# A change to a kernel

A Trainium2 kernel in raw Bass. Each change is traced through the code before it is run; then its result is given, and at the end why.

## The inputs

From the reference program:

~~~python
kernel_name = 'mk_macaron_d1_jaxref_r8_023bc1'
_drawn_inputs = setup_inputs
def setup_inputs(seed: int=0):
    np.random.seed(seed)
    _w = jnp.asarray
    def _L0_attn_setup():
        import jax, jax.numpy as jnp
        import numpy as np
        KEY_DIM = 16
        key = jax.random.key(seed)
        k1, k2, k3, k4, k5 = jax.random.split(key, 5)
        B, N, D, H, KD, VD = (2, 256, 128, 16, 16, 64)
        return {'x': jax.random.normal(k1, (B, N, D), dtype=jnp.float32), 'query_proj': jax.random.normal(k2, (H, KD, D), dtype=jnp.float32) * 0.02, 'key_proj': jax.random.normal(k3, (H, KD, D), dtype=jnp.float32) * 0.02, 'value_proj': jax.random.normal(k4, (H, VD, D), dtype=jnp.float32) * 0.02, 'output_proj': jax.random.normal(k5, (D, H, VD), dtype=jnp.float32) * 0.02}
    _L0_attn_in = _L0_attn_setup()
    def _L0_ffn_setup():
        import jax, jax.numpy as jnp
        import numpy as np
        NS, L, H = (8, 256, 128)
        M, E, K = (512, 8, 2)
        EPS = 1e-09
        key = jax.random.key(seed)
        ks = jax.random.split(key, 5)
        s = 0.02
        return {'x': jax.random.normal(ks[0], (NS, L, H), jnp.float32), 'Wr': jax.random.normal(ks[1], (H, E), jnp.float32) * s, 'br': jnp.zeros((E,), jnp.float32), 'W1': jax.random.normal(ks[2], (E, H, M), jnp.float32) * s, 'b1': jnp.zeros((E, M), jnp.float32), 'W2': jax.random.normal(ks[3], (E, M, H), jnp.float32) * s, 'b2': jnp.zeros((E, H), jnp.float32)}
    _L0_ffn_in = _L0_ffn_setup()
    _d = {'L0_attn_x': _L0_attn_in['x'], 'L0_attn_query_proj': _L0_attn_in['query_proj'], 'L0_attn_key_proj': _L0_attn_in['key_proj'], 'L0_attn_value_proj': _L0_attn_in['value_proj'], 'L0_attn_output_proj': _L0_attn_in['output_proj'], 'L0_ffn_Wr': _L0_ffn_in['Wr'], 'L0_ffn_br': _L0_ffn_in['br'], 'L0_ffn_W1': _L0_ffn_in['W1'], 'L0_ffn_b1': _L0_ffn_in['b1'], 'L0_ffn_W2': _L0_ffn_in['W2'], 'L0_ffn_b2': _L0_ffn_in['b2']}
    _x0 = _d['L0_attn_x']
    _d['L0_attn_x'] = jax.random.normal(jax.random.fold_in(jax.random.key(seed), 1), (2, 1024, 128), dtype=_x0.dtype)
    del _x0
    return _d
def setup_inputs(seed=0):
    import zlib
    import numpy as np
    out = dict(_drawn_inputs(seed))
    spreads = {'L0_ffn_br': (0.0, 0.1), 'L0_ffn_b1': (0.0, 0.469), 'L0_ffn_b2': (0.0, 0.1)}
    factors = {'L0_attn_query_proj': 8.0,
     'L0_attn_key_proj': 8.0,
     'L0_attn_value_proj': 8.0,
     'L0_attn_output_proj': 8.0}
    for name, (base, spread) in spreads.items():
        noise = np.random.default_rng([zlib.crc32(name.encode()), seed]).standard_normal(out[name].shape)
        drawn = base * np.exp(spread * noise) if base else spread * noise
        out[name] = jnp.asarray(drawn.astype(out[name].dtype))
    for name, factor in factors.items():
        out[name] = (out[name] * factor).astype(out[name].dtype)
    return out
~~~

## The kernel

This version passes the check below. Parts that the changes do not touch are left out, as marked.

~~~python
import concourse.bass as bass
from concourse import mybir
from contextlib import ExitStack
F32 = mybir.dt.float32
F32R = mybir.dt.float32r
ALU = mybir.AluOpType
ACT = mybir.ActivationFunctionType
AX = mybir.AxisListType
P = 128
D = 128
B, N = 2, 1024
TOK = B * N
NT = TOK // P
GR = TOK // 512
TPG = NT // GR
E, M = 8, 512
MC = M // P
H, KD, VD = 16, 16, 64
MT = N // P
NP = H // 2
PAIRS = B * NP
# ... lines 22 to 27 stand in the diff
C_ID, C_PRI = 0, P
C_W = P + E
def macaron_kernel(nc, x, cst, wqk, wv, wo, wr, br, w1, b1, w2, b2, out):
    ctx = ExitStack()
    with ctx:
        def sem(name):
            return ctx.enter_context(nc.semaphore(name))
        def sb(name, shape, dt, stack=ctx):
            return stack.enter_context(nc.sbuf_tensor(name, shape, dt))
        ps = ctx.enter_context(nc.psum_tensor("ps", [P, 8 * 512], F32))
        def bank(b, n=1):
            return ps[:, b * 512:(b + n) * 512]
        xt = sb("xt", [P, NT, D], F32)
        xhi = sb("xhi", [P, TOK], F32R)
        xlo = sb("xlo", [P, TOK], F32R)
# ... lines 43 to 50 left out
        mhalf = sb("mhalf", [P, TPG], F32)
        warm = sb("warm", [P, TPG], F32)
# ... lines 53 to 55 left out
        b2_sb = sb("b2_sb", [P, E], F32)
# ... lines 57 to 63 left out
        gb = sb("gb", [P, 2, TOK], F32, ffn)
        acc = sb("acc", [P, TOK], F32, ffn)
        ysc = sb("ysc", [P, 2, 512], F32, ffn)
# ... lines 67 to 82 left out
        V = sb("V", [P, NT, H * VD], F32, att)
        early = ExitStack()
        first_oT = sb("first_oT", [P, N], F32, early)
        sthi = sb("sthi", [P, 4, 512], F32R, early)
        stlo = sb("stlo", [P, 4, 512], F32R, early)
        wqkhi = sb("wqkhi", [P, 4 * P], F32R, early)
        wqklo = sb("wqklo", [P, 4 * P], F32R, early)
        wvhi = sb("wvhi", [P, H * VD], F32R, early)
        wvlo = sb("wvlo", [P, H * VD], F32R, early)
# ... lines 92 to 94 left out
        qs = sb("qs", [P, 2, N], F32R, att)
        ks = sb("ks", [P, 2, N], F32R, att)
# ... lines 97 to 100 left out
        rsum = sb("rsum", [P, 2 * VRING], F32, att)
        raw = ExitStack()
        wqkraw = sb("wqkraw", [P, 4 * P], F32, raw)
        wvraw = sb("wvraw", [P, H * VD], F32, raw)
# ... lines 105 to 117 stand in the diff
                self.k, self.src = k, src
                self.back = sem(f"n{k}_back")
                self.res = sem(f"n{k}_res")
                self.st = sem(f"n{k}_st")
# ... lines 122 to 127 left out
                self.hi = sem(f"n{k}_hi")
                self.lo = sem(f"n{k}_lo")
        norms = [Norm(0, None), Norm(1, acc), Norm(2, None), Norm(3, acc)]
        Y_BANKS = (4, 6, 7, 5)
# ... lines 132 to 138 stand in the diff
            for t in range(TPG):
                at = (g * TPG + t) * P
                last = nc.tensor.transpose(bank(back_bank(n, g))[:, t * P:(t + 1) * P], n.src[:, at:at + P], ident)
            last.then_inc(n.back, 1)
        def residual_dve(dve, n, g):
            dve.wait_ge(n.back, g - 1 if n.k == 2 else g + 1)
            xg = xt[:, g * TPG:(g + 1) * TPG, :]
            nc.vector.tensor_tensor(xg, xg, bank(back_bank(n, g)).rearrange("p (t d) -> p t d", d=D),
                                    ALU.add).then_inc(n.res, 1)
# ... lines 148 to 158 stand in the diff
        def high_act(act, n, g):
            cols = slice(g * 512, (g + 1) * 512)
            act.wait_ge(n.fwd, g + 1)
            if n.k != 1:
                nc.scalar.activation(xf[:, cols], bank(forward_bank(n, g)), ACT.Copy).then_inc(n.x32, 1)
            nc.scalar.activation(xhi[:, cols], bank(forward_bank(n, g)), ACT.Copy).then_inc(n.hi, 1)
        def rstd_pool(pool, n, g):
            r = rstd[:, g * TPG:(g + 1) * TPG]
            pool.wait_ge(n.mv, g + 1)
            nc.gpsimd.tensor_scalar(r, mv[:, g * TPG:(g + 1) * TPG, 1], LN_EPS, None, ALU.add).then_inc(n.eps, 1)
            pool.wait_ge(n.eps, g + 1)
            nc.gpsimd.tensor_tensor(r, r, mhalf[:, :], ALU.pow).then_inc(n.rstd, 1)
        def statistics_dve(dve, n, g):
            if n.k == 0:
                dve.wait_ge(s_x[g], 16)
            elif n.k == 2 and g < 2:
                dve.wait_ge(s_res, TPG * (g + 1))
            else:
                dve.wait_ge(n.res, g - 1 if n.k == 2 else g + 1)
            for t in range(g * TPG, (g + 1) * TPG):
                last = nc.vector.bn_stats(stats[:, t, :], xt[:, t, :])
            last.then_inc(n.st, 1)
            dve.wait_ge(n.st, g + 1)
            for t in range(g * TPG, (g + 1) * TPG):
                last = nc.vector.bn_aggr(mv[:, t, :], stats[:, t, :])
            last.then_inc(n.mv, 1)
        def scaled_dve(dve, n, g):
            dve.wait_ge(n.rstd, g + 1)
            if g >= 2:
                dve.wait_ge(n.fwd, g - 1)
            for t in range(TPG):
                a = g * TPG + t
                last = nc.vector.tensor_scalar(xn[:, g % 2, t, :], xt[:, a, :], mv[:, a, 0:1], rstd[:, a:a + 1],
                                               ALU.subtract, ALU.mult)
            last.then_inc(n.xn, 1)
        def low_dve(dve, n, g):
            cols = slice(g * 512, (g + 1) * 512)
            dve.wait_ge(n.hi, g + 1)
            nc.vector.tensor_tensor(xlo[:, cols], bank(forward_bank(n, g)), xhi[:, cols].bitcast(F32),
                                    ALU.subtract).then_inc(n.lo, 1)
        class Ffn:
            def __init__(self, f, n, after):
# ... lines 201 to 211 left out
                self.wready = sem(f"f{f}_wready")
                self.h = sem(f"f{f}_h")
                self.gelu = sem(f"f{f}_gelu")
                self.hi = sem(f"f{f}_hi")
# ... lines 216 to 221 stand in the diff
                self.b1 = [sem(f"f{f}_b1{u}") for u in range(2)]
        ffns = [Ffn(0, norms[0], norms[1]), Ffn(1, norms[2], norms[3])]
        Y0 = A0 = 2
        S0 = L0 = 4
        SKEW = 3
        ACT_HI = 2
        def load_expert(q, F, e, u):
            q.dma_start(w1raw[:, u, :], w1[bass.ds(e, 1), :, :].rearrange("a p n -> (a p) n")).then_inc(F.w[u], 16)
            q.dma_start(w2raw[:, u, :], w2[bass.ds(e, 1), :, :].rearrange("a p n -> (a p) n")).then_inc(F.w[u], 16)
        def load_gates(q, F, e, u):
            src = gd[F.f].rearrange("a b -> (a b)").rearrange("(e n) -> e n", e=E)[bass.ds(e, 1), :]
            q.dma_start(gb[:, u, :], src.broadcast_to([P, TOK])).then_inc(F.gb[u], 16)
        def load_bias(q, F, e, u):
            q.dma_start(b1_sb[:, u, :], b1[bass.ds(e, 1), :, :].rearrange("a p n -> (a p) n")).then_inc(F.b1[u], 16)
# ... lines 236 to 245 left out
        def high_weights(F, u):
            nc.scalar.activation(w1hi[:, u, :], w1raw[:, u, :], ACT.Copy)
            nc.scalar.activation(w2hi[:, u, :], w2raw[:, u, :], ACT.Copy).then_inc(F.whi, 1)
# ... lines 249 to 251 left out
                                    ALU.subtract).then_inc(F.wready, 1)
        def ffn_sync(sp, F):
            sp.wait_ge(F.gTs, 1)
            sp.dma_start(gd[F.f], gT[:, :]).then_inc(F.gd, 16)
# ... lines 256 to 270 stand in the diff
                body(i)
            last(E // 2 - 1)
        def next_expert(i, s):
            return s % GR == 0 and not (isinstance(i, int) and i == E // 2 - 1 and s >= GR)
        def logits_pe(pe, F, g):
            pe.wait_ge(F.n.x32, g + 1)
            for t in range(g * TPG, (g + 1) * TPG):
                last = nc.tensor.matmul(bank(5)[:, t * E:(t + 1) * E], xf[:, t * P:(t + 1) * P], wr_sb[:, :],
                                        start=True, stop=True)
            last.then_inc(F.logit, 1)
        def ffn_pe(pe, F, outproj):
            n = F.n
            def hidden(i, s):
                u, tt = (s // GR) % 2, s % GR
                if tt == 0:
                    pe.wait_ge(F.wready, i * 2 + (s // GR + 1))
                if isinstance(i, int) and i == 0 and s < GR:
                    pe.wait_ge(n.lo, tt + 1)
                for mc in range(MC):
                    if not (isinstance(i, int) and i == 0 and s == 0):
                        pe.wait_ge(F.lo, i * 32 + (4 * s + mc - 3 + L0))
                    w = slice(mc * P, (mc + 1) * P)
                    cols = slice(tt * 512, (tt + 1) * 512)
                    nc.tensor.matmul(bank(mc), w1lo[:, u, w], xhi[:, cols], start=True, stop=False)
                    nc.tensor.matmul(bank(mc), w1hi[:, u, w], xlo[:, cols], start=False, stop=False)
                    nc.tensor.matmul(bank(mc), w1hi[:, u, w], xhi[:, cols], start=False, stop=True).then_inc(F.h, 1)
            def output(i, s):
                u = s // GR
                pe.wait_ge(F.scaled, i * 8 + (s + S0 - 3))
                y = bank(Y_BANKS[s % 4])
                for mc in range(MC):
                    pe.wait_ge(F.lo, i * 32 + (4 * s + mc + 1 + L0))
# ... lines 303 to 307 left out
            def first():
# ... lines 309 to 315 left out
                if outproj:
                    pe.wait_ge(n.res, 1)
# ... lines 318 to 320 left out
                if outproj:
                    pe.wait_ge(n.res, 2)
# ... lines 323 to 332 left out
                nc.tensor.transpose(bank(5)[:, P:2 * P], gte[:, :, :].rearrange("p e t -> p (e t)"),
# ... lines 334 to 340 left out
                for s in range(2 * GR):
                    hidden(i, s + 1)
                    output(i, s)
# ... lines 344 to 353 stand in the diff
            n = F.n
            def front(i, s):
                u = s // GR % 2
                if s % GR == 0:
                    act.wait_ge(F.b1[u], i * 16 + (s // (2 * GR) + 1) * 16)
                for mc in range(MC):
                    act.wait_ge(F.h, i * 32 + (4 * s + mc + 1))
                    if mc == ACT_HI:
                        act.wait_ge(F.y, i * 8 + (s + Y0 - 1))
                    if mc >= ACT_HI:
                        nc.scalar.activation(hhi[:, s % 2, mc, :], bank(mc), ACT.Gelu, bias=b1_sb[:, u, mc:mc + 1])
                    nc.scalar.activation(bank(mc), bank(mc), ACT.Gelu,
                                         bias=b1_sb[:, u, mc:mc + 1]).then_inc(F.gelu, 1)
            def back(i, s):
                if s % GR == 0:
                    u = (s // GR + 1) % 2
                    act.wait_ge(F.y, i * 8 + (s + Y0))
                    act.wait_ge(F.w[u], (i + (s // GR + 1) // 2) * 32 + 32)
                    high_weights(F, u)
            def first():
# ... lines 374 to 382 left out
                nc.scalar.activation(ex[:, :, :], pr[:, :, :], ACT.Exp).then_inc(F.ex, 1)
# ... lines 384 to 392 left out
            def last(i):
                for s in range(2 * GR - 1):
                    front(i, s + 1)
                    if s == 0:
                        back(i, s)
            ffn_units(act, first, body, last)
        def ffn_pool(pool, F):
            def add(i, s):
                tt = s % GR
                pool.wait_ge(F.scaled, i * 8 + (s + 1 + S0))
                a = acc[:, tt * 512:(tt + 1) * 512]
                nc.gpsimd.tensor_tensor(a, a, ysc[:, s % 2, :], ALU.add).then_inc(F.acc, 1)
            def weights(i, s):
# ... lines 406 to 417 stand in the diff
                    att_weights_pool(pool)
            def body(i):
                for s in range(2 * GR):
                    add(i, s)
                    weights(i, s)
            def last(i):
                for s in range(2 * GR):
                    add(i, s)
                    if s == 5 and F.after.k == 1:
                        rstd_pool(pool, F.after, 0)
            ffn_units(pool, first, body, last)
        def marks_dve(dve, F):
            nc.vector.memset(mark[:, 0 + 4 * F.f:1 + 4 * F.f], 0.0).then_inc(F.scaled, S0)
            nc.vector.memset(mark[:, 1 + 4 * F.f:2 + 4 * F.f], 0.0).then_inc(F.acc, A0)
            nc.vector.memset(mark[:, 2 + 4 * F.f:3 + 4 * F.f], 0.0).then_inc(F.y, Y0)
            nc.vector.memset(mark[:, 3 + 4 * F.f:4 + 4 * F.f], 0.0).then_inc(F.lo, L0)
        def ffn_dve(dve, F):
            n = F.n
            def router():
# ... lines 437 to 500 left out
                nc.vector.scalar_tensor_tensor(gte[:, :, :].rearrange("p e t -> p t e"), gw[:, :, :], 0.5,
                                               over(col[:, 0, :]), ALU.mult, ALU.mult).then_inc(F.g, 1)
            def chunks(i, s, part, gates=iter(()), links=0):
                for mc in part:
                    dve.wait_ge(F.gelu, i * 32 + (4 * s + mc + 1))
                    if mc < ACT_HI:
                        nc.vector.tensor_copy(hhi[:, s % 2, mc, :], bank(mc)).then_inc(F.hi, 1)
                        for _ in range(links):
                            next(gates, None)
                        dve.wait_ge(F.hi, i * 8 * ACT_HI + (ACT_HI * s + mc + 1))
                    nc.vector.tensor_tensor(hlo[:, s % 2, mc, :], bank(mc), hhi[:, s % 2, mc, :].bitcast(F32),
                                            ALU.subtract).then_inc(F.lo, 1)
                    for _ in range(links):
                        next(gates, None)
            def front(i, s, gates=iter(()), links=0):
                dve.wait_ge(F.y, i * 8 + (s + Y0 - 1))
# ... lines 517 to 532 stand in the diff
                if n.k == 0:
                    statistics_dve(dve, n, 0)
                    statistics_dve(dve, n, 1)
                    scaled_dve(dve, n, 0)
                    statistics_dve(dve, n, 2)
                    scaled_dve(dve, n, 1)
                    low_dve(dve, n, 0)
                    statistics_dve(dve, n, 3)
                    low_dve(dve, n, 1)
                    scaled_dve(dve, n, 2)
                    scaled_dve(dve, n, 3)
# ... lines 544 to 546 left out
                else:
# ... lines 548 to 553 left out
                    front(0, 0)
                    scaled_dve(dve, n, 2)
                    residual_dve(dve, n, 3)
                    statistics_dve(dve, n, 3)
                    low_dve(dve, n, 2)
                    scaled_dve(dve, n, 3)
                front(0, 1)
                low_dve(dve, n, 3)
                gates = router()
                for _ in range(3):
                    next(gates)
                front(0, 2, gates, 2)
# ... lines 566 to 576 stand in the diff
                    front(i, s + SKEW)
                    back(i, s)
            def last(i):
                m = F.after
                front(i, 3)
                back(i, 0)
                front(i, 4)
                back(i, 1)
# ... lines 585 to 610 stand in the diff
        s_whi = sem("s_whi")
        s_wlo = sem("s_wlo")
        s_qk = sem("s_qk")
        s_qkhi = sem("s_qkhi")
        s_qklo = sem("s_qklo")
# ... lines 616 to 621 stand in the diff
        s_max = sem("s_max")
        s_exp = sem("s_exp")
        s_rs = sem("s_rs")
        s_vs = sem("s_vs")
        s_av = [sem(f"s_av{half}") for half in range(2)]
# ... lines 627 to 636 stand in the diff
            return k * MT
        def last_step(k):
            return k * MT + MT - 1
        def att_weights_sync(sp):
            sp.dma_start(wqkraw[:, :], wqk).then_inc(s_wqk, 16)
            sp.dma_start(wvraw[:, :], wv).then_inc(s_wv, 16)
            sp.dma_start(wo_sb[:, :, :], wo.rearrange("(p hh) v d -> (hh v) p d", hh=2)).then_inc(s_wo, 16)
        def att_weights_act(act):
            act.wait_ge(s_wqk, 16)
            nc.scalar.activation(wqkhi[:, :], wqkraw[:, :], ACT.Copy).then_inc(s_whi, 1)
            act.wait_ge(s_wv, 16)
            nc.scalar.activation(wvhi[:, :], wvraw[:, :], ACT.Copy).then_inc(s_whi, 1)
        def att_weights_pool(pool):
# ... lines 650 to 652 left out
            nc.gpsimd.tensor_tensor(wvlo[:, :], wvraw[:, :], wvhi[:, :].bitcast(F32), ALU.subtract).then_inc(s_wlo, 1)
        def att_sync(sp):
            def load_pair(k):
# ... lines 656 to 686 stand in the diff
                if k == NP:
                    first_weights_sync(sp, ffns[1])
        def att_pe(pe):
# ... lines 690 to 728 stand in the diff
                    for u in heads:
                        t, x = divmod(u, 2)
                        k, m = divmod(t, MT)
                        if half == 0 and m == 0 and x == 0:
                            pe.wait_ge(s_pair[k % 2], 16 * PAIR_DMAS * (k // 2 + 1))
                        if half == 0 and u >= SLOTS:
                            pe.wait_ge(s_max, u - SLOTS + 1)
                        rows = slice(x * 64, (x + 1) * 64)
                        last = nc.tensor.matmul(bank(slot_bank(u) + half), ks[rows, k % 2, m * P:(m + 1) * P],
                                                qs[rows, k % 2, half * 512:(half + 1) * 512], start=True, stop=True)
                        if half == 1:
                            last.then_inc(s_s, 1)
            def products(t, half):
# ... lines 742 to 744 left out
                if m == 0 and k > 0:
                    pe.wait_ge(s_o[half], k)
                if half == 1 and m == 0 and k >= NP:
                    pe.wait_ge(s_res, k - NP + 1)
                for x in range(2):
                    last = nc.tensor.matmul(bank(6 + half)[x * VD:(x + 1) * VD, :], vs[:, t % VRING, x * VD:(x + 1) * VD],
                                            ef[:, (2 * t + x) % ERING, half * 512:(half + 1) * 512],
                                            start=(m == 0), stop=(m == MT - 1))
                last.then_inc(s_av[half], 1)
            def outproj(b, j, o):
                for p in range(NP):
# ... lines 756 to 764 stand in the diff
                k, m = divmod(t, MT)
                if m == 0 and k >= NP:
                    pe.wait_ge(s_o[0], k)
                    pe.wait_ge(s_o[1], k)
                    outproj(0, k - NP, bank(7)[:, 0:D]).then_inc(s_op, 1)
# ... lines 770 to 772 left out
            def outproj_group(g):
                for tt in range(TPG):
                    last = outproj(1, (g - 2) * TPG + tt, bank(back_bank(norms[2], g))[:, tt * D:(tt + 1) * D])
# ... lines 776 to 797 stand in the diff
                nc.scalar.activation(ef[:, c, :], ef[:, c, :], ACT.Exp, scale=-1.0, bias=nmax[:, c:c + 1],
                                     accum_out=esum[:, c:c + 1]).then_inc(s_exp, 1)
            def second_half(k):
# ... lines 801 to 832 stand in the diff
                if u >= ERING:
                    dve.wait_ge(s_av[1], (u - ERING) // 2 + 1)
                nc.vector.tensor_scalar(ef[:, c, :], bank(slot_bank(u), 2), -1.0, None, ALU.mult, ALU.min,
# ... lines 836 to 838 left out
                dve.wait_ge(s_exp, 2 * t + 2)
                nc.vector.reciprocal(rsum[:, r:r + 2], esum[:, c:c + 2]).then_inc(s_rs, 1)
            def first_half(k):
# ... lines 842 to 848 stand in the diff
                dve.wait_ge(s_op, j + 1)
# ... lines 850 to 855 stand in the diff
                    if u == 2 * last_step(k) + 5:
                        first_half(k)
                    if k >= NP - 1 and u == 2 * first_step(k + 1) + 6:
                        residual(k - NP + 1)
            statistics_dve(dve, norms[2], 0)
            inverses(STEPS - 1)
            statistics_dve(dve, norms[2], 1)
            first_half(PAIRS - 1)
        def att_pool(pool):
            for t in range(STEPS):
                if t == first_step(NP + 4):
                    first_weights_pool(pool, ffns[1])
# ... lines 868 to 873 left out
                nc.gpsimd.tensor_tensor(vs[:, t % VRING, :].rearrange("q (h v) -> q h v", h=2),
                                        V[:, b * MT + m, p * 2 * VD:(p + 1) * 2 * VD].rearrange("q (h v) -> q h v", h=2),
                                        rsum[:, r:r + 2].unsqueeze(2).broadcast_to([P, 2, VD]),
                                        ALU.mult).then_inc(s_vs, 1)
        block = ctx.enter_context(nc.Block())
        @block.sync
        def _(sp):
            def load_x(g):
                sp.dma_start(xt[:, g * TPG:(g + 1) * TPG, :], x_v[g]).then_inc(s_x[g], 16)
# ... lines 883 to 889 left out
            sp.dma_start(br_sb[:, :], br.unsqueeze(0).broadcast_to([P, E])).then_inc(s_cst, 16)
            sp.dma_start(b2_sb[:, :], b2).then_inc(s_cst, 16)
# ... lines 892 to 898 left out
            for g in range(GR):
                sp.wait_ge(norms[3].res, g + 1)
                sp.dma_start(out_v[g], xt[:, g * TPG:(g + 1) * TPG, :]).then_inc(s_out, 16)
# ... lines 902 to 905 left out
        def _(pool):
            nc.gpsimd.memset(mhalf[:, :], -0.5).then_inc(s_fill, 1)
            pool.wait_ge(s_fill, 1)
            for g in range(3):
                rstd_pool(pool, norms[0], g)
            first_weights_pool(pool, ffns[0])
            rstd_pool(pool, norms[0], 3)
            ffn_pool(pool, ffns[0])
            for g in range(1, GR):
                rstd_pool(pool, norms[1], g)
            att_pool(pool)
            for g in range(GR):
                rstd_pool(pool, norms[2], g)
            ffn_pool(pool, ffns[1])
# ... lines 920 to 932 stand in the diff
            att_dve(dve)
# ... lines 934 to 939 stand in the diff
            ffn_pe(pe, ffns[1], outproj_group)
            for g in (2, 3):
                back_pe(pe, norms[3], g)
def kernel(L0_attn_x, L0_attn_query_proj, L0_attn_key_proj, L0_attn_value_proj, L0_attn_output_proj,
# ... lines 944 to 947 left out
    query = np.asarray(L0_attn_query_proj).reshape(KD, H, D).transpose(1, 0, 2)
# ... lines 949 to 974 left out
~~~

## The check

Each version is built for the chip and then run in the instruction-level simulator with its race detector on. The run must end, and the outputs must be finite and agree with the reference within bounds. A version can fail by a data race, a semaphore race, a deadlock, NaN or inf, wrong values, a read of memory that it has not written, or a refusal by the build. The simulator fills memory that was never written with NaN and refuses most reads of bytes that still belong to an earlier tile.

## Change 1, to the kernel above

~~~diff
--- before.py
+++ after.py
@@ -22,6 +22,7 @@
 STEPS = PAIRS * MT
 ERING, VRING, SLOTS = 8, 4, 3
 LEAD = 5
+WARM = 4
 LN_EPS = 1e-5
 EPS = 1e-9
 SCALE = float(KD) ** -0.5
@@ -105,13 +106,14 @@
         raw.close()
         ef = sb("ef", [P, ERING, N], F32, att)
         att.close()
-        qkd = nc.dram_tensor("qk_parts", [2, 2, H, KD, TOK], F32, kind="Internal").ap()
+        qkd = nc.dram_tensor("qk_parts", [2, H, KD, 4, TOK], F32, kind="Internal").ap()
         gd = [nc.dram_tensor(f"gates{f}", [P, P], F32, kind="Internal").ap() for f in range(2)]
         x_v = x.rearrange("b n d -> (b n) d").rearrange("(g t p) d -> g p t d", g=GR, p=P)
         out_v = out.rearrange("b n d -> (b n) d").rearrange("(g t p) d -> g p t d", g=GR, p=P)
         s_x = [sem(f"s_x{g}") for g in range(GR)]
         s_cst = sem("s_cst")
         s_fill = sem("s_fill")
+        s_warm = sem("s_warm")
         s_out = sem("s_out")
         class Norm:
             def __init__(self, k, src):
@@ -132,7 +134,7 @@
         def back_bank(n, g):
             return 4 if n.k == 2 else (4, 6, 0, 1)[g]
         def forward_bank(n, g):
-            return (4, 6, 7, 6)[g] if n.k == 1 else 6 + g % 2
+            return (4, 3, 3, 3)[g] if n.k == 1 else 6 + g % 2
         def back_pe(pe, n, g):
             F = ffns[n.k // 2]
             pe.wait_ge(F.acc, A0 + GR * (E - 2) + g + 1)
@@ -148,11 +150,9 @@
         def forward_pe(pe, n, g):
             pe.wait_ge(n.xn, g + 1)
             if g >= 2:
-                pe.wait_ge(n.lo, g - 1)
+                pe.wait_ge(n.lo, g if n.k == 1 else g - 1)
             elif n.k == 1:
                 pe.wait_ge(n.res, g + 1)
-            if g == 2 and n.k == 1:
-                pe.wait_ge(ffns[0].scaled, S0 + GR * E)
             for t in range(TPG):
                 last = nc.tensor.transpose(bank(forward_bank(n, g))[:, t * P:(t + 1) * P], xn[:, g % 2, t, :], ident)
             last.then_inc(n.fwd, 1)
@@ -216,6 +216,7 @@
                 self.lo = sem(f"f{f}_lo")
                 self.y = sem(f"f{f}_y")
                 self.scaled = sem(f"f{f}_scaled")
+                self.gated = sem(f"f{f}_gated")
                 self.acc = sem(f"f{f}_acc")
                 self.w = [sem(f"f{f}_w{u}") for u in range(2)]
                 self.gb = [sem(f"f{f}_gb{u}") for u in range(2)]
@@ -256,15 +257,21 @@
             sp.wait_ge(F.gd, 16)
             for e in range(2):
                 load_gates(sp, F, e, e)
-            with sp.Fori(0, E // 2 - 1) as i:
+            def refill(i):
                 for u in range(2):
                     sp.wait_ge(F.wready, i * 2 + (u + 1))
                     load_expert(sp, F, i * 2 + (u + 2), u)
                 for u in range(2):
                     sp.wait_ge(F.gelu, i * 32 + 16 * (u + 1))
                     load_bias(sp, F, i * 2 + (u + 2), u)
-                    sp.wait_ge(F.scaled, i * 8 + (S0 + 4 * (u + 1)))
+                    if isinstance(i, int):
+                        sp.wait_ge(F.gated, GR * (u + 1))
+                    else:
+                        sp.wait_ge(F.scaled, i * 8 + (S0 + 4 * (u + 1)))
                     load_gates(sp, F, i * 2 + (u + 2), u)
+            refill(0)
+            with sp.Fori(1, E // 2 - 1) as i:
+                refill(i)
         def ffn_units(eng, first, body, last):
             first()
             with eng.Fori(1, E // 2 - 1) as i:
@@ -344,10 +351,9 @@
             def last(i):
                 for s in range(2 * GR - 1):
                     hidden(i, s + 1)
-                    if s == 2 * GR - 2:
-                        back_pe(pe, F.after, 0)
+                    if s >= 2 * GR - 3:
+                        back_pe(pe, F.after, s - 2 * GR + 3)
                     output(i, s)
-                back_pe(pe, F.after, 1)
                 output(i, 2 * GR - 1)
             ffn_units(pe, first, body, last)
         def ffn_act(act, F):
@@ -406,12 +412,33 @@
                 if s % GR == GR - 2:
                     pool.wait_ge(F.whi, i * 2 + (s // GR + 3))
                     low_weights(F, s // GR)
+            def gate_first(tt):
+                if tt == 0:
+                    pool.wait_ge(F.gb[0], 16)
+                pool.wait_ge(F.scaled, S0 + tt + 1)
+                a = acc[:, tt * 512:(tt + 1) * 512]
+                nc.gpsimd.tensor_tensor(a, a, gb[:, 0, tt * 512:(tt + 1) * 512], ALU.mult).then_inc(F.gated, 1)
+            def gate_second(s):
+                tt = s % GR
+                if tt == 0:
+                    pool.wait_ge(F.gb[1], 16)
+                pool.wait_ge(F.scaled, S0 + s + 1)
+                y = ysc[:, s % 2, :]
+                nc.gpsimd.tensor_tensor(y, y, gb[:, 1, tt * 512:(tt + 1) * 512], ALU.mult).then_inc(F.gated, 1)
             def first():
                 pool.wait_ge(F.whi, 2)
                 low_weights(F, 1)
-                pool.wait_ge(F.scaled, S0 + 3)
                 weights(0, 2)
-                for s in range(GR, 2 * GR):
+                gate_first(0)
+                pool.wait_ge(F.gated, 1)
+                gate_second(4)
+                pool.wait_ge(F.gated, 2)
+                add(0, 4)
+                for tt in range(1, GR):
+                    gate_first(tt)
+                for s in range(GR + 1, 2 * GR):
+                    gate_second(s)
+                    pool.wait_ge(F.gated, s + 1)
                     add(0, s)
                     weights(0, s)
                 if F.f == 0:
@@ -517,16 +544,18 @@
                 chunks(i, s, range(MC), gates, links)
             def back(i, s):
                 u, tt = s // GR, s % GR
+                dve.wait_ge(F.y, i * 8 + (s + 1 + Y0))
+                if isinstance(i, int) and i == 0:
+                    into = acc[:, tt * 512:(tt + 1) * 512] if s < GR else ysc[:, s % 2, :]
+                    if s >= GR + 2:
+                        dve.wait_ge(F.acc, s + A0 - 1 - GR)
+                    nc.vector.tensor_scalar(into, bank(Y_BANKS[s % 4]), b2_sb[:, u:u + 1], None,
+                                            ALU.add).then_inc(F.scaled, 1)
+                    return
                 if tt == 0:
                     dve.wait_ge(F.gb[u], i * 16 + 16)
-                dve.wait_ge(F.y, i * 8 + (s + 1 + Y0))
-                if isinstance(i, int) and i == 0 and s < GR:
-                    into = acc[:, tt * 512:(tt + 1) * 512]
-                else:
-                    into = ysc[:, s % 2, :]
-                    if not (isinstance(i, int) and i == 0 and s < GR + 2):
-                        dve.wait_ge(F.acc, i * 8 + (s + A0 - 1 - GR))
-                nc.vector.scalar_tensor_tensor(into, bank(Y_BANKS[s % 4]), b2_sb[:, bass.ds(i * 2 + u, 1)],
+                dve.wait_ge(F.acc, i * 8 + (s + A0 - 1 - GR))
+                nc.vector.scalar_tensor_tensor(ysc[:, s % 2, :], bank(Y_BANKS[s % 4]), b2_sb[:, bass.ds(i * 2 + u, 1)],
                                                gb[:, u, tt * 512:(tt + 1) * 512], ALU.add,
                                                ALU.mult).then_inc(F.scaled, 1)
             def first():
@@ -566,11 +595,13 @@
                 front(0, 3, gates, 2)
                 for _ in gates:
                     pass
+                back(0, 0)
+                back(0, 1)
                 dve.wait_ge(F.gT, 1)
                 nc.vector.tensor_copy(gT[:, :], bank(5)[:, P:2 * P]).then_inc(F.gTs, 1)
-                for s in range(2 * GR):
-                    if s > 0:
-                        front(0, s + SKEW)
+                front(0, 4)
+                for s in range(2, 2 * GR):
+                    front(0, s + SKEW)
                     back(0, s)
             def body(i):
                 for s in range(2 * GR):
@@ -585,26 +616,28 @@
                 front(i, 5)
                 back(i, 2)
                 back(i, 3)
+                back(i, 4)
                 front(i, 6)
-                back(i, 4)
+                residual_dve(dve, m, 0)
                 back(i, 5)
+                if m.k == 1:
+                    statistics_dve(dve, m, 0)
                 dve.wait_ge(F.y, i * 8 + (6 + Y0))
                 chunks(i, 7, (0, 1))
-                residual_dve(dve, m, 0)
+                if m.k == 1:
+                    scaled_dve(dve, m, 0)
                 chunks(i, 7, (2, 3))
+                back(i, 6)
                 if m.k == 1:
-                    statistics_dve(dve, m, 0)
-                    back(i, 6)
-                    scaled_dve(dve, m, 0)
+                    residual_dve(dve, m, 1)
                     back(i, 7)
-                    residual_dve(dve, m, 1)
                     low_dve(dve, m, 0)
                     statistics_dve(dve, m, 1)
                 else:
-                    back(i, 6)
+                    residual_dve(dve, m, 1)
                     back(i, 7)
-                    for g in range(1, GR):
-                        residual_dve(dve, m, g)
+                    residual_dve(dve, m, 2)
+                    residual_dve(dve, m, 3)
             ffn_units(dve, first, body, last)
         s_wv = sem("s_wv")
         s_wqk = sem("s_wqk")
@@ -616,6 +649,7 @@
         s_st = [sem(f"s_st{u}") for u in range(4)]
         s_v = sem("s_v")
         s_va = sem("s_va")
+        s_vd = sem("s_vd")
         s_wo = sem("s_wo")
         s_pair = [sem(f"s_pair{u}") for u in range(2)]
         s_s = sem("s_s")
@@ -627,10 +661,16 @@
         s_o = [sem(f"s_o{half}") for half in range(2)]
         s_op = sem("s_op")
         s_res = sem("s_res")
-        V_BANKS = (4, 5, 0, 1)
+        VA, VALL = 16, 2 * NT
         UNITS = [(what, hg, g) for g in range(GR) for what in range(2) for hg in range(2)]
-        PAIR_DMAS = 16
+        PAIR_DMAS = 2
+        ST = 4 * 16
         HEADS = 2 * STEPS
+        def value_bank(unit):
+            return (7, 2, 6)[unit % 3] if unit < VA else (6, 7)[unit % 2]
+        def value_tile(unit):
+            t, half = divmod(unit, 2)
+            return V[:, t, half * 512:(half + 1) * 512]
         def slot_bank(u):
             return 2 * (u % SLOTS)
         def first_step(k):
@@ -656,31 +696,29 @@
                 b, p = divmod(k, NP)
                 u = k % 2
                 cols = slice(b * N, (b + 1) * N)
-                for hh in range(2):
-                    for block in range(4):
-                        rows = slice(hh * 64 + block * KD, hh * 64 + (block + 1) * KD)
-                        q_part = qkd[0, block // 2, 2 * p + hh, :, cols]
-                        k_part = qkd[1, block % 2, 2 * p + hh, :, cols]
-                        sp.dma_start(qs[rows, u, :].bitcast(F32), q_part).then_inc(s_pair[u], 16)
-                        sp.dma_start(ks[rows, u, :].bitcast(F32), k_part).then_inc(s_pair[u], 16)
+                for what, tile in enumerate((qs, ks)):
+                    rows = qkd[what, 2 * p:2 * p + 2, :, :, cols].rearrange("h k j n -> (h k j) n")
+                    sp.dma_start(tile[:, u, :].bitcast(F32), rows).then_inc(s_pair[u], 16)
             def stage(n):
                 what, hg, g = UNITS[n]
                 sp.wait_ge(s_qklo, n + 1)
-                rows = slice(hg * 8, hg * 8 + 8)
+                heads = slice(hg * 8, hg * 8 + 8)
                 for part, st in enumerate((sthi, stlo)):
-                    dst = qkd[what, part, rows, :, g * 512:(g + 1) * 512].rearrange("h k n -> (h k) n")
-                    sp.dma_start(dst, st[:, n % 4, :].bitcast(F32)).then_inc(s_st[n % 4], 16)
+                    for copy in range(2):
+                        block = (2 * part + copy, 2 * copy + part)[what]
+                        dst = qkd[what, heads, :, block, g * 512:(g + 1) * 512].rearrange("h k n -> (h k) n")
+                        sp.dma_start(dst, st[:, n % 4, :].bitcast(F32)).then_inc(s_st[n % 4], 16)
             half = len(UNITS) // B
             for n in range(half):
                 stage(n)
             for u in range(4):
-                sp.wait_ge(s_st[u], 32 * half // 4)
+                sp.wait_ge(s_st[u], ST * half // 4)
             load_pair(0)
             for n in range(half, len(UNITS)):
                 stage(n)
             load_pair(1)
             for u in range(4):
-                sp.wait_ge(s_st[u], 32 * len(UNITS) // 4)
+                sp.wait_ge(s_st[u], ST * len(UNITS) // 4)
             for k in range(2, PAIRS):
                 sp.wait_ge(s_s, 2 * first_step(k - 1))
                 load_pair(k)
@@ -690,39 +728,42 @@
             n = norms[1]
             forward_pe(pe, n, 0)
             back_pe(pe, n, 2)
-            back_pe(pe, n, 3)
             pe.wait_ge(s_wlo, 2)
-            def values(unit):
-                t, half = divmod(unit, 2)
-                if unit == 2:
-                    pe.wait_ge(n.res, GR)
-                if half == 0 and t % TPG == 0:
-                    pe.wait_ge(n.lo, t // TPG + 1)
-                if unit >= 4:
-                    pe.wait_ge(s_va, unit - 3)
-                w = slice(half * 512, (half + 1) * 512)
-                cols = slice(t * P, (t + 1) * P)
-                o = bank(V_BANKS[unit % 4])
-                nc.tensor.matmul(o, xlo[:, cols], wvhi[:, w], start=True, stop=False)
-                nc.tensor.matmul(o, xhi[:, cols], wvlo[:, w], start=False, stop=False)
-                nc.tensor.matmul(o, xhi[:, cols], wvhi[:, w], start=False, stop=True).then_inc(s_v, 1)
-            for u, (what, hg, g) in enumerate(UNITS):
+            def queries(u):
+                what, hg, g = UNITS[u]
                 pe.wait_ge(n.lo, g + 1)
+                if u == 1:
+                    pe.wait_ge(ffns[0].scaled, S0 + GR * E)
                 if u >= 2:
                     pe.wait_ge(s_qklo, u - 1)
                 cols = slice(g * 512, (g + 1) * 512)
                 w = slice((what * 2 + hg) * P, (what * 2 + hg + 1) * P)
-                o = bank(2 + u % 2)
+                o = bank(4 + u % 2)
                 nc.tensor.matmul(o, wqklo[:, w], xhi[:, cols], start=True, stop=False)
                 nc.tensor.matmul(o, wqkhi[:, w], xlo[:, cols], start=False, stop=False)
                 nc.tensor.matmul(o, wqkhi[:, w], xhi[:, cols], start=False, stop=True).then_inc(s_qk, 1)
-                values(2 * u)
-                values(2 * u + 1)
-                if u < GR - 1:
-                    forward_pe(pe, n, u + 1)
-            pe.wait_ge(s_va, 2 * NT)
-            pe.wait_ge(s_qklo, len(UNITS))
-            pe.wait_ge(s_wo, 16)
+            def values(unit):
+                t, half = divmod(unit, 2)
+                if unit == 0:
+                    pe.wait_ge(ffns[0].scaled, S0 + GR * E)
+                if unit == 2:
+                    pe.wait_ge(n.res, 2)
+                if half == 0 and t % TPG == 0:
+                    pe.wait_ge(n.lo, t // TPG + 1)
+                if 3 <= unit < VA:
+                    pe.wait_ge(s_va, unit - 2)
+                elif VA <= unit < VA + 2:
+                    pe.wait_ge(s_va, unit - 1)
+                elif unit >= VA + 2 and unit % 2 == 0:
+                    pe.wait_ge(s_va, VA + (unit - VA) // 2)
+                elif unit >= VA + 2:
+                    pe.wait_ge(s_vd, (unit - VA - 1) // 2)
+                w = slice(half * 512, (half + 1) * 512)
+                cols = slice(t * P, (t + 1) * P)
+                o = bank(value_bank(unit))
+                nc.tensor.matmul(o, xlo[:, cols], wvhi[:, w], start=True, stop=False)
+                nc.tensor.matmul(o, xhi[:, cols], wvlo[:, w], start=False, stop=False)
+                nc.tensor.matmul(o, xhi[:, cols], wvhi[:, w], start=False, stop=True).then_inc(s_v, 1)
             def scores(heads):
                 heads = [u for u in heads if u < HEADS]
                 for half in range(2):
@@ -756,9 +797,35 @@
                     last = nc.tensor.matmul(o, oT[b][:, p, j * P:(j + 1) * P], wo_sb[:, p, :],
                                             start=(p == 0), stop=(p == NP - 1))
                 return last
-            scores([0])
-            scores([1, 2])
+            queries(0)
+            back_pe(pe, n, 3)
+            values(0)
+            values(1)
+            for u in range(1, 8):
+                queries(u)
+                values(2 * u)
+                values(2 * u + 1)
+                if u in (1, 3, 5):
+                    forward_pe(pe, n, (u + 1) // 2)
+            for u in range(8, len(UNITS), 2):
+                queries(u)
+                queries(u + 1)
+                values(u + 8)
+                values(u + 9)
+            for unit in range(24, 28):
+                values(unit)
+            pe.wait_ge(n.res, GR)
+            scores([0, 1])
+            values(28)
+            values(29)
+            pe.wait_ge(s_qklo, len(UNITS))
+            scores([2])
+            values(30)
+            values(31)
             scores([3, 4])
+            pe.wait_ge(s_va, VA + (VALL - VA) // 2)
+            pe.wait_ge(s_vd, (VALL - VA) // 2)
+            pe.wait_ge(s_wo, 16)
             for t in range(STEPS):
                 scores([2 * t + LEAD, 2 * t + LEAD + 1])
                 products(t, 0)
@@ -776,22 +843,30 @@
                 last.then_inc(norms[2].back, 1)
             return outproj_group
         def att_act(act):
+            nc.scalar.activation(warm[:, 1:2], mhalf[:, 0:1], ACT.Exp)
             high_act(act, norms[1], 0)
             def values(unit):
-                t, half = divmod(unit, 2)
                 act.wait_ge(s_v, unit + 1)
-                nc.scalar.activation(V[:, t, half * 512:(half + 1) * 512], bank(V_BANKS[unit % 4]),
-                                     ACT.Copy).then_inc(s_va, 1)
-            for n, (what, hg, g) in enumerate(UNITS):
+                nc.scalar.activation(value_tile(unit), bank(value_bank(unit)), ACT.Copy).then_inc(s_va, 1)
+            def high_part(n):
                 act.wait_ge(s_qk, n + 1)
                 if n >= 4:
-                    act.wait_ge(s_st[n % 4], 32 * (n // 4))
-                nc.scalar.activation(sthi[:, n % 4, :], bank(2 + n % 2), ACT.Copy,
-                                     scale=(SCALE, 1.0)[what]).then_inc(s_qkhi, 1)
+                    act.wait_ge(s_st[n % 4], ST * (n // 4))
+                nc.scalar.activation(sthi[:, n % 4, :], bank(4 + n % 2), ACT.Copy,
+                                     scale=(SCALE, 1.0)[UNITS[n][0]]).then_inc(s_qkhi, 1)
+            for n in range(8):
+                high_part(n)
                 values(2 * n)
                 values(2 * n + 1)
-                if n < GR - 1:
-                    high_act(act, norms[1], n + 1)
+                if n in (1, 3, 5):
+                    high_act(act, norms[1], (n + 1) // 2)
+            for n in range(8, len(UNITS), 2):
+                high_part(n)
+                high_part(n + 1)
+                values(n + 8)
+            values(24)
+            values(26)
+            values(28)
             def exps(u):
                 c = u % ERING
                 act.wait_ge(s_max, u + 1)
@@ -801,32 +876,54 @@
                 b, p = divmod(k, NP)
                 if k == 1:
                     for u in range(4):
-                        act.wait_ge(s_st[u], 32 * len(UNITS) // 4)
+                        act.wait_ge(s_st[u], ST * len(UNITS) // 4)
                 act.wait_ge(s_av[1], last_step(k) + 1)
                 nc.scalar.activation(oT[b][:, p, 512:1024], bank(7), ACT.Copy).then_inc(s_o[1], 1)
             for u in range(HEADS):
                 if u == 2 * first_step(NP + 4):
                     first_weights_act(act, ffns[1])
                 exps(u)
+                if u == 0:
+                    values(30)
                 for k in range(PAIRS - 1):
                     if u == 2 * last_step(k) + 5:
                         second_half(k)
+            nc.scalar.activation(warm[:, 2:3], mhalf[:, 0:1], ACT.Gelu)
             second_half(PAIRS - 1)
         def att_dve(dve):
             n = norms[1]
-            scaled_dve(dve, n, 1)
-            for g in (2, 3):
-                residual_dve(dve, n, g)
-                statistics_dve(dve, n, g)
-            for u, (what, hg, g) in enumerate(UNITS):
+            def low_part(u):
                 dve.wait_ge(s_qkhi, u + 1)
-                nc.vector.scalar_tensor_tensor(stlo[:, u % 4, :], bank(2 + u % 2), (SCALE, 1.0)[what],
+                nc.vector.scalar_tensor_tensor(stlo[:, u % 4, :], bank(4 + u % 2), (SCALE, 1.0)[UNITS[u][0]],
                                                sthi[:, u % 4, :].bitcast(F32), ALU.mult,
                                                ALU.subtract).then_inc(s_qklo, 1)
-                if u < GR - 1:
-                    low_dve(dve, n, u + 1)
-                if u < GR - 2:
-                    scaled_dve(dve, n, u + 2)
+            def values(unit):
+                dve.wait_ge(s_v, unit + 1)
+                nc.vector.tensor_copy(value_tile(unit), bank(value_bank(unit))).then_inc(s_vd, 1)
+            scaled_dve(dve, n, 1)
+            low_part(0)
+            residual_dve(dve, n, 2)
+            statistics_dve(dve, n, 2)
+            low_part(1)
+            residual_dve(dve, n, 3)
+            low_part(2)
+            low_dve(dve, n, 1)
+            scaled_dve(dve, n, 2)
+            low_part(3)
+            statistics_dve(dve, n, 3)
+            low_part(4)
+            low_dve(dve, n, 2)
+            scaled_dve(dve, n, 3)
+            low_part(5)
+            low_part(6)
+            low_dve(dve, n, 3)
+            low_part(7)
+            for u in range(8, len(UNITS), 2):
+                low_part(u)
+                low_part(u + 1)
+                values(u + 9)
+            values(25)
+            values(27)
             def maxima(u):
                 c = u % ERING
                 dve.wait_ge(s_s, u + 1)
@@ -842,7 +939,7 @@
                 b, p = divmod(k, NP)
                 if k == 1:
                     for u in range(4):
-                        dve.wait_ge(s_st[u], 32 * len(UNITS) // 4)
+                        dve.wait_ge(s_st[u], ST * len(UNITS) // 4)
                 dve.wait_ge(s_av[0], last_step(k) + 1)
                 nc.vector.tensor_copy(oT[b][:, p, 0:512], bank(6)).then_inc(s_o[0], 1)
             def residual(j):
@@ -850,6 +947,8 @@
                 nc.vector.tensor_tensor(xt[:, j, :], xt[:, j, :], bank(7)[:, 0:D], ALU.add).then_inc(s_res, 1)
             for u in range(HEADS):
                 maxima(u)
+                if u < 2:
+                    values(29 + 2 * u)
                 if u % 2 == 1 and u >= 3:
                     inverses((u - 3) // 2)
                 for k in range(PAIRS - 1):
@@ -920,13 +1019,14 @@
         @block.scalar
         def _(act):
             act.wait_ge(s_fill, 1)
-            nc.scalar.activation(warm[:, :], mhalf[:, :], ACT.Copy)
+            nc.scalar.activation(warm[:, 0:1], mhalf[:, 0:1], ACT.Gelu)
             first_weights_act(act, ffns[0])
             ffn_act(act, ffns[0])
             att_act(act)
             ffn_act(act, ffns[1])
         @block.vector
         def _(dve):
+            nc.vector.memset(acc[:, 0:512], 0.0).then_inc(s_warm, 1)
             for F in ffns:
                 marks_dve(dve, F)
             ffn_dve(dve, ffns[0])
@@ -934,6 +1034,9 @@
             ffn_dve(dve, ffns[1])
         @block.tensor
         def _(pe):
+            pe.wait_ge(s_warm, 1)
+            for _ in range(WARM):
+                nc.tensor.matmul(bank(7), acc[:, 0:P], acc[:, 0:512], start=True, stop=True)
             pe.wait_ge(s_cst, 64)
             ffn_pe(pe, ffns[0], None)
             outproj_group = att_pe(pe)
~~~

### Trace

1. The diff in order.
   - WARM matmuls into bank 7 from `acc[:, 0:512]`, gated by the new `s_warm`.
   - `qkd` becomes [2, H, KD, 4, TOK], so pair loads drop to 2 DMAs and staging takes 4.
   - norms[1] forward banks become (4,3,3,3), with changed `n.lo` and `scaled` waits.
   - New semaphore `F.gated`. `ffn_sync` peels `refill(0)`, which waits on `F.gated` for `gb`.
   - `back_pe` moves earlier in `last`.
   - In trip 0, Pool does the gate multiply (`gate_first`, `gate_second`) and DVE `back` adds only b2.
   - DVE `first` and `last` are reordered.
   - Attention start: `queries` use banks 4/5, `values` use banks 7,2,6 and later 6,7, and evacuation is split between ACT (`s_va`) and DVE (`s_vd`).
   - Small ACT warm-up activations.

2. Warm-up. DVE does `memset(acc[:, 0:512], 0.0)` and increments `s_warm`; PE waits for 1, so the bytes are written before they are read. Could the first `back(0,0)` write to `acc` overtake the warm reads? It waits on `F.y`, which PE raises after later matmuls, and the Trainium skill's TensorE page says matmuls start and complete in program order. Bank 7 is next written by PE itself. The ACT writes go to separate columns of `warm`.

3. qkd layout. Old rows: q block b takes part b//2, k block b takes part b%2. New: q part p, copy c goes to block 2p+c, so b//2 = p; k goes to 2c+p, so b%2 = p. Rows become (k j) instead of (j k), the same for q and k, so the dot product over 64 rows is unchanged. Four stage DMAs add 64 = `ST`; two pair DMAs match `PAIR_DMAS = 2`.

4. DVE `back` in trip 0. s=0..3 write `acc`, s=4 and 5 write `ysc` 0 and 1. s=6 waits `F.acc` 6+2-1-4 = 3, which is A0 plus the add of s=4; s=7 waits 4, the add of s=5. Trip 1, s=0 waits 8+0+2-1-4 = 5, which is the add of s=6, the last user of `ysc` 0. Each add follows its gate multiply, so both ysc slots are protected.

5. Pool `first`, counting `F.gated`. `gate_first(0)` gives 1, `gate_second(4)` gives 2, then `add(0,4)`. The loop `for tt in range(1, GR): gate_first(tt)` gives 3, 4, 5 for tt = 1, 2, 3. Then `gate_second(5)`, `(6)`, `(7)` give 6, 7, 8. The waits `pool.wait_ge(F.gated, s + 1)` for s = 5, 6, 7 are 6, 7, 8 and match. Before `add(0,4)` the waits 1 and 2 cover both producers.

6. Can Pool deadlock? `weights(0,2)` waits `F.whi` 3. By the ACT `back` formula at s=4, that high weight load needs `F.y` 6 and `F.w[0]` 64. `refill(0)` issues those weights before its `gated` waits. `F.y` 6 means outputs 0..3, for which PE and DVE need nothing from Pool; DVE first needs Pool at `back(0,6)`. `gate_second(4)` needs only `back(0,4)`. No cycle shows, though parts of PE and ACT `first` are left out.

7. Sync's `refill(0)`. For u=0 it runs `sp.wait_ge(F.gated, GR * (u + 1))`, that is 4, then `load_gates(sp, F, 2, 0)`, a DMA writing all of `gb[:, 0, :]`, columns 0 to 2047. Which reads of slot 0 has the value 4 covered? From step 5 the first four increments are `gate_first(0)`, `gate_second(4)`, `gate_first(1)`, `gate_first(2)`. One of them is a read of slot 1. `gate_first(3)`, which reads `gb[:, 0, 1536:2048]`, is the fifth.

8. Does another wait on sync close it? Earlier ones are `F.gTs` 1, `F.wready` 1 and 2, `F.gelu` 16 and the gate store `F.gd`. `F.gelu` 16 is the fourth hidden step of expert 0; none of these is raised by, or after, `gate_first(3)`. Conversely `gate_first(3)` waits only `F.scaled` S0+4, which is already met because `gate_second(4)` waited S0+5. So the write of columns 1536..2047 and this read are unordered.

9. Is it reached in time too? `gate_first(3)` stands directly after the increment that takes `gated` to 4, so it is starting or running just as sync is released. The DMA's latency may let the old bytes be read first, so values might survive, but latency is no order. The old wait on `F.scaled` S0+4 was right because DVE itself read `gb`; the new count assumes Pool finishes the four slot-0 reads first, and Pool interleaves `gate_second(4)`. For u=1 the wait is 8, which covers all four slot-1 reads. The fault is in slot 0, and repeats in the second FFN.

10. `last`. PE runs `back_pe(0)` at s=5, needing `F.acc` A0+25: the add of s=4, so bank 4 has been read. DVE has `back(i, 4)` ahead of `residual_dve(dve, m, 0)`, so no cycle. At s=6 `back_pe(1)` needs the add of s=5, from `back(i, 5)`, which precedes DVE's wait for chunk 7. Bank 6 was y of s=5 and is free by then.

11. Value banks. Unit 16 (bank 6, last used by 14) waits `s_va` 15; unit 17 (bank 7, last 15) waits 16; unit 18 waits 17; unit 19 waits `s_vd` 1, which is unit 17. These counts agree with even units on ACT and odd on DVE from 16.

12. Weighing. The warm-up, the layout, the ysc reuse and the value banks close on their counts. The finding of steps 7 to 9 does not: it holds on every schedule as an absence of order, and comes early, in trip 0 of the first FFN. The forecast is a data race on `gb` slot 0 between sync's gate reload for expert 2 and Pool's `gate_first(3)`; wrong values are the less likely way of seeing the same fault.

Verdict before the run: it fails with a data race (chance of passing: 6 in 100).

### Result

The version failed with a data race.

~~~text
RaceCondition: Single-core race (core 0)
WRITE(gb) without proper synchronization with prior op READ(gb) which is Pool instruction #26, but this WRITE is only synchronized with Pool instructions through #25. The current op is SDMA packets on HWDGE queue of SP (qSPDynamicHW) engines 0,1,2,3,4,5,6,7,8,9,10,11,12,13,14,15 (#25 on engine 0).
Prior Instruction I-432 :  PL TensorTensor wait:S[f0_scaled]>=8 out=[dt.float32@acc_set+1536:[[2048, 128], [1, 512]]] in=[dt.float32@acc_set+1536:[[2048, 128], [1, 512]], dt.float32@gb_set+1536:[[4096, 128], [1, 512]]] op=AluOpType.mult  update:S[f0_gated]++1
Current Instruction I-83 :  SP DMACopy wait:S[f0_gated]>=4 out=[dt.float32@gb_set:[[4096, 128], [1, 2048]]] in=[dt.float32@gates0_set+4096:[[0, 128], [1, 2048]]] queue=qSPDynamicHW mode=Copy oob_is_err=True cce_op=AluOpType.bypass single_packet=False ant_dge_precooked=True  update:S[f0_gb0]+=16
~~~

## Trying a fix

Steps 7 and 9 already found this fault. Pool #26, `gate_first(3)`, reads `gb` from column 1536 and is the fifth `f0_gated` increment; sync's DMA waits only for 4, thus for Pool #25. Slot 0 needs `GR + 1`; slot 1 needs 8, already right.

~~~diff
--- before.py
+++ after.py
@@ -266,5 +266,5 @@
                     load_bias(sp, F, i * 2 + (u + 2), u)
                     if isinstance(i, int):
-                        sp.wait_ge(F.gated, GR * (u + 1))
+                        sp.wait_ge(F.gated, (GR + 1, 2 * GR)[u])
                     else:
                         sp.wait_ge(F.scaled, i * 8 + (S0 + 4 * (u + 1)))
~~~

Five increments cover all four reads of slot 0, and eight cover slot 1. The later sync wait adds no cycle: `gate_first(3)` needs only `F.scaled` S0+4 and the weights already issued, while expert 2 and bias slot 0 are loaded before this wait. Both FFNs use the patched line. The remaining risk is a second fault in the reordered tail or the attention start, which the early race hid; the printed bank counts there close. Chance of passing: 84 in 100.

The patched version passed the check.

The run confirms that this message is gone and that no second fault followed in the simulator; the patched version was not run on a chip. The patch cures the fault: the slot-0 reload gives up only its overlap with `gate_first(3)`. No other place needs mending. The forecast's "needs only `F.scaled` S0+4 and the weights" is false: Pool's earlier waits on `F.gb[0]`, `F.gb[1]` and S0+5 come first too.

## Why change 1 failed

The rule is that of a counting wait, read from the code: an overwrite must be ordered after the last reader of those bytes, and where one counting wait gives that order, its count must reach that reader. Before the change DVE's `back` read `gb` and raised `F.scaled` slot by slot, so S0+4 covered slot 0.

A chip would be exposed too. The Trainium skill's GPSIMD page gives about 2.6 cycles per element, roughly 1.1 µs for 512 columns at 1.2 GHz, and its DMA page gives about 0.6 µs to first byte, so the new gates can land during the read (not run).

The trace in hindsight. The forecast was right, and steps 5 and 7 to 9 decided it.

Step 6 is false in three phrases. "PE and DVE need nothing from Pool": DVE's `scaled_dve` waits `n.rstd`, which `rstd_pool` raises on Pool, and PE's `hidden` waits `F.wready`, raised in `low_weights`, which Pool calls (its body is partly left out). "DVE first needs Pool at `back(0,6)`" fails for the same reason. Those Pool instructions stand before `weights(0,2)`, so no cycle follows from them. "`gate_second(4)` needs only `back(0,4)`" leaves out `pool.wait_ge(F.gb[1], 16)`; sync issues that gate load before `refill(0)`, after the gate store that waits on `F.gTs`.

Step 6 also leaned on left-out parts of PE and ACT `first`. The pass of the patched version settles that deadlock doubt, and agrees with steps 10 and 11, for the simulator only.

To carry over. When reads of a double-buffered tile move to another engine and one semaphore counts reads of both slots, list the increments in that engine's issue order and check that each refill waits for at least the number of that slot's last reader, unless another wait already orders it after that reader.
